# Reordering of the transposes, the first accumulation step and the hand-over from the low product pass to the high one in a raw-semaphore graph layer

A Trainium2 kernel in raw Bass, reviewed for correctness before it was run.

## The reference

~~~python
import numpy as np
import jax
import jax.numpy as jnp
def _softmax(x, axis=-1):
    return jax.nn.softmax(x, axis=axis)
def _gelu(x):
    return jax.nn.gelu(x, approximate=True)
def _silu(x):
    return jax.nn.silu(x)
def _sigmoid(x):
    return jax.nn.sigmoid(x)
def _layernorm(x, axis=-1, eps=1e-05):
    m = jnp.mean(x, axis=axis, keepdims=True)
    v = jnp.var(x, axis=axis, keepdims=True)
    return (x - m) / jnp.sqrt(v + eps)
def _scatter_add(tgt, idx, src, axis=0):
    return tgt.at[idx].add(src)
def _segment_sum(src, seg, n):
    return jax.ops.segment_sum(src, seg, n)
kernel_name = 'mk_adj_preln_d1_adj_r2_f6f162'
def setup_inputs(seed: int=0):
    np.random.seed(seed)
    _w = jnp.asarray
    def _rec_inputs():
        import jax
        import jax.numpy as jnp
        _gk = jax.random.key(seed)
        x = 7.22e-05 + 1 * jax.random.normal(jax.random.fold_in(_gk, 1), (1354, 512), jnp.float32)
        _a = jax.random.bernoulli(jax.random.fold_in(_gk, 2), 0.00295421, (1354, 1354))
        _a = jnp.logical_or(_a, jnp.swapaxes(_a, -1, -2))
        _a = jnp.logical_or(_a, jnp.eye(1354, dtype=bool))
        _af = _a.astype(jnp.float32)
        _d = jnp.maximum(_af.sum(-1), 1.0) ** (-0.5)
        _af = _af * _d[..., :, None] * _d[..., None, :]
        adj = _af
        return (x, adj)
    x, adj = _rec_inputs()
    def _L0_gnn_setup():
        import jax, jax.numpy as jnp
        import numpy as np
        N = 4096
        D = 512
        def adjacent_mat(adj):
            adj = adj + jnp.eye(adj.shape[0], dtype=adj.dtype)
            deg = jnp.sum(adj, axis=1)
            dinv = jnp.where(deg > 0, deg ** (-0.5), 0.0).astype(adj.dtype)
            return dinv[:, None] * adj * dinv[None, :]
        key = jax.random.key(seed)
        k1, k2 = jax.random.split(key)
        x = jax.random.normal(k1, (N, D), dtype=jnp.float32)
        Coefficient2 = 1e-08 * jnp.ones((N, N), dtype=jnp.float32)
        A = jax.random.uniform(k2, (N, N), dtype=jnp.float32)
        return {'x': x, 'Coefficient2': Coefficient2, 'A': A}
    _L0_gnn_all = _L0_gnn_setup()
    _L0_gnn_in = {k: v for k, v in _L0_gnn_all.items() if k in ()}
    del _L0_gnn_all
    return {'x': x, 'adj': adj}
def reference(x, adj):
    import jax
    import jax.numpy as jnp
    def _L0_gnn_ref(x, Coefficient2, A):
        import jax, jax.numpy as jnp
        import numpy as np
        N = 4096
        D = 512
        def adjacent_mat(adj):
            adj = adj + jnp.eye(adj.shape[0], dtype=adj.dtype)
            deg = jnp.sum(adj, axis=1)
            dinv = jnp.where(deg > 0, deg ** (-0.5), 0.0).astype(adj.dtype)
            return dinv[:, None] * adj * dinv[None, :]
        A_c = jax.lax.stop_gradient(A)
        adj = adjacent_mat((A_c + A_c.T) * 0.5)
        y = Coefficient2 @ adj
        y = y @ x
        return y
    h = jnp.maximum(_layernorm(x, axis=-1), 0.0)
    x = x + _L0_gnn_ref(h, adj, adj)
    return x
_drawn_inputs = setup_inputs
def setup_inputs(seed=0):
    import zlib
    import numpy as np
    out = dict(_drawn_inputs(seed))
    spreads = {}
    factors = {}
    for name, (base, spread) in spreads.items():
        noise = np.random.default_rng([zlib.crc32(name.encode()), seed]).standard_normal(out[name].shape)
        drawn = base * np.exp(spread * noise) if base else spread * noise
        out[name] = jnp.asarray(drawn.astype(out[name].dtype))
    for name, factor in factors.items():
        out[name] = (out[name] * factor).astype(out[name].dtype)
    return out
~~~

## The kernel before

This version passed the check below.

~~~python
import concourse.bass as bass
from concourse import mybir
from contextlib import ExitStack
WARM_UP = 0
CFG = ([0, 2, 2] + [1] * 8, 1, 2, 3)
def graph_layer(nc: bass.Bass, x: bass.AP, A: bass.AP, out: bass.AP):
    f32 = mybir.dt.float32
    f32r = mybir.dt.float32r
    ALU = mybir.AluOpType
    ACT = mybir.ActivationFunctionType
    AX = mybir.AxisListType
    P = 128
    N, D = x.shape
    NB = -(-N // P)
    TAIL = N - (NB - 1) * P
    T64 = 64
    LO = 6
    HALVES = ((0, LO), (LO, NB))
    NHI = NB - LO
    NSEQ = NHI + NB
    SLOTS = 4
    EPS = 1e-5
    ACT_G, DVE_A, DVE_B, DVE_C = CFG
    TINY = 1.1754943508222875e-38
    SECOND = [*range(LO, NB - 2), NB - 1, NB - 2]
    TAIL_AT = SECOND.index(NB - 1)
    def size(i):
        return TAIL if i == NB - 1 else P
    def end(i):
        return min(i * P, N)
    CUTS = ((0, 4), (4, 6), (6, 9), (9, NB))
    GROUPS = [[(max(a, n), b) for a, b in CUTS if b > n] for n in range(NB)]
    FIRST = [sum(len(g) for g in GROUPS[:n]) for n in range(NB + 1)]
    below = [max(a, n + 1) < b for n in range(NB) for a, b in GROUPS[n]]
    BELOW = [sum(below[:q]) for q in range(len(below) + 1)]
    LOW = [FIRST[n] + sum(b <= LO for a, b in GROUPS[n]) for n in range(NB)]
    PARTS = [len(GROUPS[0])] + [1 + FIRST[n + 1] - LOW[n] + (n > LO) for n in range(1, NB)]
    EARLY = FIRST[2]
    PLACES = {4: (0, 5, 10, 15), 3: (0, 6, 12), 2: (0, 6), 1: (0,)}
    LATE = (1, 2, 6, 10, 14, 17)
    DUP = P - TAIL
    MIX = 3 * TAIL - P
    X, Y = NB - 1, NB
    def chunk(s, half):
        return NB - 1 if s == half == 0 else NB + 2 * s + half
    def step_chunk(k):
        return k if k < NB - 1 else NB
    ctx = ExitStack()
    with ctx:
        def sb(name, shape, dt):
            return ctx.enter_context(nc.sbuf_tensor(name, shape, dt))
        def sem(name):
            return ctx.enter_context(nc.semaphore(name))
        def next_offset():
            return -(-nc.sbuf_base // 32) * 32
        def at(name, shape, dt, offset):
            return nc.alloc_sbuf_tensor_at(name, shape, dt, offset=offset)
        z_at = next_offset()
        sb("zone_z", [P, NB * 2 * D], f32)
        g_at = next_offset()
        sb("zone_g", [P, NB * 2 * D], f32)
        lo_bytes = (NB + 1) * LO * P * 4
        A_lo = at("A_lo", [P, NB + 1, LO * P], f32, z_at)
        x_in = at("x_in", [P, 2, D], f32, z_at + lo_bytes)
        xr = at("xr", [P, 2, D], f32, z_at + lo_bytes + 2 * D * 4)
        z = at("z", [P, NB, 2, D], f32r, z_at)
        g = at("g", [P, NB, 2, D], f32r, g_at)
        x_res = at("x_res", [P, NB, D], f32, g_at)
        y_out = at("y_out", [P, NB, D], f32, g_at + NB * D * 4)
        A_hi = sb("A_hi", [P, NB + 1, N - LO * P], f32)
        AT = sb("AT", [P, NB + 1, N], f32)
        ring = sb("ring", [P, SLOTS, 2, LO * P], f32r)
        rest_tail = sb("rest_tail", [P, D], f32r)
        minus_rests = sb("minus_rests", [P, 1], f32)
        ident = sb("ident", [P, P], f32)
        neg_half = sb("neg_half", [P, 2], f32)
        stats = sb("stats", [P, NB, 6], f32)
        moments = sb("moments", [P, NB, 2], f32)
        sums = sb("sums", [P, NB, 4], f32)
        degree = sb("degree", [P, NB], f32)
        positive = sb("positive", [P, NB], f32)
        base = sb("base", [P, NB, 2], f32)
        power = sb("power", [P, NB, 2], f32)
        g_scale = sb("g_scale", [P, NB], f32)
        z_scale = sb("z_scale", [P, NB], f32)
        bank = [ctx.enter_context(nc.psum_tensor(f"bank{b}", [P, D], f32)) for b in range(8)]
        load_lo = [sem(f"load_lo{n}") for n in range(LO)]
        load_hi = [sem(f"load_hi{n}") for n in range(NB - 1)]
        x_done = [sem(f"x_done{n}") for n in range(NB)]
        res_done = sem("res_done")
        tail_lo_done = sem("tail_lo_done")
        tail_hi_done = sem("tail_hi_done")
        tail_at_done = sem("tail_at_done")
        tail_g_done = sem("tail_g_done")
        tail_z_done = sem("tail_z_done")
        minus_ones = sem("minus_ones")
        minus_ready = sem("minus_ready")
        out_done = sem("out_done")
        ident_zero = sem("ident_zero")
        ident_ready = sem("ident_ready")
        exponent_ready = sem("exponent_ready")
        row_transposed = sem("row_transposed")
        col_transposed = sem("col_transposed")
        row_stored = sem("row_stored")
        at_stored = sem("at_stored")
        eye_added = sem("eye_added")
        c_added = sem("c_added")
        r_added = sem("r_added")
        heads = sem("heads")
        rests = sem("rests")
        chunk_used = sem("chunk_used")
        sums_ready = sem("sums_ready")
        stats_ready = sem("stats_ready")
        moments_ready = sem("moments_ready")
        var_ready = sem("var_ready")
        xr_ready = sem("xr_ready")
        degree_ready = sem("degree_ready")
        base_ready = sem("base_ready")
        power_ready = sem("power_ready")
        scale_ready = sem("scale_ready")
        g_head = sem("g_head")
        g_ready = sem("g_ready")
        z_scale_ready = sem("z_scale_ready")
        z_head = sem("z_head")
        drained = sem("drained")
        def S_blocks(rows, i0, i1):
            if i1 <= LO:
                return A_lo[:, rows, i0 * P:end(i1)]
            return A_hi[:, rows, i0 * P - LO * P:end(i1) - LO * P]
        def slots_of(s):
            return [chunk(s, half) % SLOTS for half in range(2)]
        def column(s):
            i = SECOND[s] if s < NHI else s - NHI
            cols = size(i)
            if s < NHI:
                return (lambda ks, r: A_hi[0:r, ks, (i - LO) * P:(i - LO) * P + cols]), cols
            return (lambda ks, r: AT[0:r, ks, i * P:i * P + cols]), cols
        LAST_IN = [max(q for q in range(EARLY) if (q + 3) % 4 == pair) for pair in range(LO // 2)]
        def group_banks(q):
            pair = 3 if q >= EARLY else (q + 3) % 4
            return bank[2 * pair], bank[2 * pair + 1]
        steps = [(n, j, FIRST[n] + j, a, b) for n in range(NB) for j, (a, b) in enumerate(GROUPS[n])]
        NQ = len(steps)
        def groups_of(n):
            return [s for s in steps if s[0] == n]
        full = (NB - 1) * P
        TAIL_PARTS = ((0, T64), (T64, TAIL))
        def row_block(n, i0, i1):
            return S_blocks(n, i0, i1), A[n * P:(n + 1) * P, i0 * P:end(i1)]
        def column_block(n, i0, i1):
            return (S_blocks(slice(i0, i1), n, n + 1),
                    A[i0 * P:i1 * P, n * P:(n + 1) * P].rearrange("(k p) c -> p k c", p=P))
        def tail_rows(i0, i1):
            return [(S_blocks(NB - 1, i0, i1)[p0:p1], A[full + p0:full + p1, i0 * P:end(i1)])
                    for p0, p1 in TAIL_PARTS]
        def loads_lo(n):
            found = [row_block(n, n, LO)]
            if n + 1 < LO:
                found.append(column_block(n, n + 1, LO))
            return found
        def loads_hi(n):
            found = [row_block(n, max(n, LO), NB)]
            if n + 1 < NB - 1:
                found.append(column_block(n, max(n + 1, LO), NB - 1))
            if n == 0:
                found += tail_rows(0, 2)
            if n == 2:
                found += tail_rows(2, LO) + tail_rows(LO, NB)
            return found
        block = ctx.enter_context(nc.Block())
        @block.sync
        def _(sp):
            for n in range(NB - 1):
                if n < LO:
                    for dst, src in loads_lo(n):
                        sp.dma_start(dst, src).then_inc(load_lo[n], 16)
                for dst, src in loads_hi(n):
                    sp.dma_start(dst, src).then_inc(load_hi[n], 16)
                if n < 2:
                    sp.dma_start(x_in[:, n, :], x[n * P:(n + 1) * P, :]).then_inc(x_done[n], 16)
            def repeat_tail(t, done):
                for dst, block, src in ((slice(TAIL, P), X, slice(0, DUP)), (slice(0, T64), Y, slice(0, T64)),
                                        (slice(T64, TAIL), Y, slice(T64, TAIL)),
                                        (slice(TAIL, MIX), Y, slice(DUP, TAIL))):
                    sp.dma_start(t[dst, block, :], t[src, X, :]).then_inc(done, 16)
            sp.wait_ge(r_added, BELOW[FIRST[LO]])
            repeat_tail(A_lo, tail_lo_done)
            sp.wait_ge(c_added, NQ)
            sp.wait_ge(r_added, BELOW[NQ])
            sp.wait_ge(sums_ready, NB - 1 - LO)
            repeat_tail(A_hi, tail_hi_done)
            sp.wait_ge(g_ready, NB)
            sp.dma_start(g[TAIL:P, NB - 1, 0, :].bitcast(f32),
                         rest_tail[0:DUP, :].bitcast(f32)).then_inc(tail_g_done, 16)
            sp.dma_start(g[TAIL:MIX, NB - 1, 1, :].bitcast(f32),
                         rest_tail[DUP:TAIL, :].bitcast(f32)).then_inc(tail_g_done, 16)
            sp.wait_ge(row_stored, NQ)
            sp.wait_ge(at_stored, BELOW[NQ])
            repeat_tail(AT, tail_at_done)
            sp.wait_ge(drained, TAIL_AT + 1)
            sp.dma_start(z[TAIL:P, NB - 1, 0, :].bitcast(f32),
                         rest_tail[0:DUP, :].bitcast(f32)).then_inc(tail_z_done, 16)
            sp.dma_start(z[TAIL:MIX, NB - 1, 1, :].bitcast(f32),
                         rest_tail[DUP:TAIL, :].bitcast(f32)).then_inc(tail_z_done, 16)
            sp.wait_ge(chunk_used, chunk(NHI, 0))
            sp.dma_start(x_res[:, 0:NB - 1, :], x[0:full, :].rearrange("(k p) d -> p k d", p=P)
                         ).then_inc(res_done, 16)
            for p0, p1 in TAIL_PARTS:
                sp.dma_start(x_res[p0:p1, NB - 1, :], x[full + p0:full + p1, :]).then_inc(res_done, 16)
            with sp.Fori(0, NB - 1) as m:
                sp.wait_ge(drained, NHI + 1 + m)
                sp.dma_start(out[bass.ds(m * P, P), :], y_out[:, bass.ds(m, 1), :].rearrange("p o d -> p (o d)")
                             ).then_inc(out_done, 16)
            sp.wait_ge(drained, NSEQ)
            for p0, p1 in TAIL_PARTS:
                sp.dma_start(out[full + p0:full + p1, :], y_out[p0:p1, NB - 1, :]).then_inc(out_done, 16)
            sp.wait_ge(out_done, (NB + 1) * 16)
        @block.gpsimd
        def _(pool):
            nc.gpsimd.memset(ident[:], 0.0).then_inc(ident_zero, 1)
            nc.gpsimd.memset(neg_half[:], -0.5).then_inc(exponent_ready, 1)
            pool.wait_ge(ident_zero, 1)
            nc.gpsimd.affine_select(out=ident[:], in_=ident[:], compare_op=ALU.not_equal, fill=1.0, base=0,
                                    pattern=[[-1, P]], channel_multiplier=1).then_inc(ident_ready, 1)
            nc.gpsimd.memset(minus_rests[:], -1.0).then_inc(minus_ones, 1)
            pool.wait_ge(minus_ones, 1)
            nc.gpsimd.affine_select(out=minus_rests[:], in_=minus_rests[:], compare_op=ALU.is_gt, fill=0.0,
                                    base=TAIL, pattern=[[0, 1]], channel_multiplier=-1).then_inc(minus_ready, 1)
            pool.wait_ge(exponent_ready, 1)
            def add_columns(n, groups):
                for _, _, q, a, b in groups:
                    a = max(a, n + 1)
                    if a >= b:
                        continue
                    pool.wait_ge(at_stored, BELOW[q + 1])
                    parts = []
                    if b > a and min(b, NB - 1) > a:
                        parts.append((P, slice(a, min(b, NB - 1))))
                    if b == NB:
                        parts.append((TAIL, slice(NB - 1, NB)))
                    for r, ks in parts:
                        blocks = S_blocks(ks, n, n + 1)[0:r]
                        last = nc.gpsimd.tensor_tensor(blocks, blocks, AT[0:r, ks, n * P:(n + 1) * P], ALU.add)
                    last.then_inc(r_added, 1)
            def powers(n):
                r = size(n)
                pool.wait_ge(var_ready, n + 1)
                pool.wait_ge(base_ready, n + 1)
                nc.gpsimd.tensor_tensor(power[0:r, n, :], base[0:r, n, :], neg_half[0:r, :],
                                        ALU.pow).then_inc(power_ready, 1)
            add_columns(0, groups_of(0)[:2])
            powers(0)
            add_columns(0, groups_of(0)[2:])
            add_columns(1, groups_of(1))
            for n in range(1, NB):
                powers(n)
                if n + 1 < NB:
                    add_columns(n + 1, groups_of(n + 1))
        @block.scalar
        def _(act):
            def store_row(n, _, q, a, b):
                act.wait_ge(row_transposed, q + 1)
                nc.scalar.copy(AT[0:size(n), n, a * P:end(b)],
                               group_banks(q)[0][0:size(n), 0:end(b) - a * P]).then_inc(row_stored, 1)
            def store_column(n, _, q, a, b):
                a2, full_end = max(a, n + 1), min(b, NB - 1)
                if a2 >= b:
                    return
                act.wait_ge(col_transposed, BELOW[q + 1])
                blocks = group_banks(q)[1][:, :].rearrange("p (k c) -> p k c", c=P)
                if full_end > a2:
                    last = nc.scalar.copy(AT[:, a2:full_end, n * P:(n + 1) * P],
                                          blocks[:, a2 - a:full_end - a, :])
                if b == NB:
                    last = nc.scalar.copy(AT[0:TAIL, NB - 1, n * P:(n + 1) * P], blocks[0:TAIL, NB - 1 - a, :])
                last.then_inc(at_stored, 1)
            def store_group(*group):
                store_row(*group)
                store_column(*group)
            def head_lo(n):
                r, c = P, step_chunk(n)
                act.wait_ge(c_added, LOW[n])
                if n > 0:
                    act.wait_ge(r_added, BELOW[FIRST[n]])
                if n == NB - 1:
                    act.wait_ge(tail_lo_done, 64)
                if c >= SLOTS:
                    act.wait_ge(chunk_used, c - SLOTS + 1)
                nc.scalar.activation(ring[0:r, c % SLOTS, 0, :], A_lo[0:r, n, :], ACT.Copy,
                                     accum_out=sums[0:r, n, 0:1] if n > 0 else None).then_inc(heads, 1)
            def sum_below(n):
                r, w = size(n), (n - LO) * P
                nc.scalar.activation(A_hi[0:r, n, 0:w], A_hi[0:r, n, 0:w], ACT.Copy,
                                     accum_out=sums[0:r, n, PARTS[n] - 1:PARTS[n]]).then_inc(sums_ready, 1)
            def head_g(n):
                r = size(n)
                act.wait_ge(scale_ready, n + 1)
                for part in (0,) if n < NB - 1 else (0, 1):
                    nc.scalar.activation(g[0:r, n, part, :], xr[0:r, n % 2, :], ACT.Copy,
                                         scale=g_scale[0:r, n:n + 1]).then_inc(g_head, 1)
                if n + 2 < NB:
                    for p0, p1 in ((0, P),) if n + 2 < NB - 1 else TAIL_PARTS:
                        act.dma_start(x_in[p0:p1, n % 2, :], x[(n + 2) * P + p0:(n + 2) * P + p1, :]
                                      ).then_inc(x_done[n + 2], 16)
            low, high = groups_of(0)[:2], groups_of(0)[2:]
            for group in low:
                store_group(*group)
            for group in high:
                store_row(*group)
            head_lo(0)
            for group in high:
                store_column(*group)
            others = groups_of(1)[2:]
            for group in groups_of(1)[:2]:
                store_group(*group)
            head_g(0)
            for group in others:
                store_group(*group)
            def head_half(c, slot, half, source, cols):
                k0, k1 = HALVES[half]
                act.wait_ge(chunk_used, c - SLOTS + 1)
                v = ring[:, slot, 0, 0:(k1 - k0) * P].rearrange("p (k c) -> p k c", c=P)
                nc.scalar.copy(v[:, :, 0:cols], source(slice(k0, k1), P)).then_inc(heads, 1)
            def head_of(s, halves=(0, 1)):
                for half in halves:
                    head_half(chunk(s, half), slots_of(s)[half], half, *column(s))
            for n in range(1, NB):
                if n == NB - 1:
                    head_of(0, (0,))
                head_lo(n)
                if n > LO:
                    sum_below(n)
                todo = groups_of(n + 1) if n + 1 < NB else []
                for group in todo[:ACT_G[n]]:
                    store_group(*group)
                head_g(n)
                for group in todo[ACT_G[n]:]:
                    store_group(*group)
            act.wait_ge(sums_ready, NB - 1 - LO)
            act.wait_ge(tail_hi_done, 64)
            head_of(0, (1,))
            head_of(1)
            def z_evac(i, src):
                r = size(i)
                for part in (0,) if i < NB - 1 else (0, 1):
                    nc.scalar.activation(z[0:r, i, part, :], src[0:r, :], ACT.Copy,
                                         scale=z_scale[0:r, i:i + 1]).then_inc(z_head, 1)
            act.wait_ge(chunk_used, NB + 1)
            act.wait_ge(rests, NB + 1)
            act.wait_ge(g_ready, NB)
            act.wait_ge(z_scale_ready, 1)
            for i in range(LO):
                z_evac(i, bank[i])
            for s in range(2, 2 + NHI):
                if s == NHI:
                    act.wait_ge(tail_at_done, 64)
                head_of(s)
                act.wait_ge(chunk_used, chunk(s - 2, 2))
                z_evac(SECOND[s - 2], bank[6 + (s - 2) % 2])
            with act.Fori(0, (NSEQ - 1 - (2 + NHI)) // 2) as it:
                for odd in range(2):
                    s0 = 2 + NHI + odd
                    for half in range(2):
                        head_half(chunk(s0, half) + 4 * it, slots_of(s0)[half], half,
                                  lambda ks, r: AT[0:r, ks, bass.ds((s0 - NHI + 2 * it) * P, P)], P)
            head_of(NSEQ - 1)
        @block.vector
        def _(dve):
            def statistics(n):
                r = size(n)
                dve.wait_ge(x_done[n], 16 if n < NB - 1 else 32)
                nc.vector.bn_stats(stats[0:r, n, :], x_in[0:r, n % 2, :]).then_inc(stats_ready, 1)
            def mean_and_variance(n):
                r = size(n)
                dve.wait_ge(stats_ready, n + 1)
                nc.vector.bn_aggr(moments[0:r, n, :], stats[0:r, n, :]).then_inc(moments_ready, 1)
            def centre(n):
                r = size(n)
                dve.wait_ge(moments_ready, n + 1)
                nc.vector.tensor_scalar(base[0:r, n, 0:1], moments[0:r, n, 1:2], EPS, None,
                                        ALU.add).then_inc(var_ready, 1)
                nc.vector.tensor_scalar(xr[0:r, n % 2, :], x_in[0:r, n % 2, :], moments[0:r, n, 0:1], 0.0,
                                        ALU.subtract, ALU.max).then_inc(xr_ready, 1)
            def add_group(n, _, q, a, b):
                r = size(n)
                dve.wait_ge(row_stored, q + 1)
                if a == n:
                    diag = S_blocks(n, n, n + 1)[0:r]
                    nc.vector.scalar_tensor_tensor(out=diag, in0=ident[0:r, 0:r], scalar=2.0, in1=diag,
                                                   op0=ALU.mult, op1=ALU.add).then_inc(eye_added, 1)
                    dve.wait_ge(eye_added, n + 1)
                blocks = S_blocks(n, a, b)[0:r]
                if b <= LO and n > 0:
                    last = nc.vector.tensor_tensor(blocks, blocks, AT[0:r, n, a * P:end(b)], ALU.add)
                else:
                    part = 1 + q - LOW[n] if n > 0 else q
                    last = nc.vector.scalar_tensor_tensor(out=blocks, in0=blocks, scalar=1.0,
                                                          in1=AT[0:r, n, a * P:end(b)], op0=ALU.mult, op1=ALU.add,
                                                          accum_out=sums[0:r, n, part:part + 1])
                last.then_inc(c_added, 1)
            def degrees(n):
                r = size(n)
                if n > 0:
                    dve.wait_ge(heads, step_chunk(n) + 1)
                dve.wait_ge(c_added, FIRST[n + 1])
                if n > LO:
                    dve.wait_ge(sums_ready, n - LO)
                nc.vector.reduce_sum(degree[0:r, n:n + 1], sums[0:r, n, 0:PARTS[n]], AX.X).then_inc(degree_ready, 1)
                dve.wait_ge(degree_ready, n + 1)
                nc.vector.tensor_scalar(positive[0:r, n:n + 1], degree[0:r, n:n + 1], 0.0, None, ALU.is_gt)
                nc.vector.tensor_scalar(base[0:r, n, 1:2], degree[0:r, n:n + 1], 0.5, TINY,
                                        ALU.mult, ALU.max).then_inc(base_ready, 1)
            def mixed_tail(dst, head, source):
                return nc.vector.scalar_tensor_tensor(out=dst, in0=head, scalar=minus_rests[0:MIX, :], in1=source,
                                                      op0=ALU.mult, op1=ALU.add)
            def rest_lo(n):
                c = step_chunk(n)
                dve.wait_ge(heads, c + 1)
                if n < NB - 1:
                    nc.vector.tensor_tensor(ring[:, c % SLOTS, 1, :], A_lo[:, n, :],
                                            ring[:, c % SLOTS, 0, :].bitcast(f32), ALU.subtract).then_inc(rests, 1)
                else:
                    mixed_tail(ring[0:MIX, c % SLOTS, 1, :], ring[0:MIX, c % SLOTS, 0, :].bitcast(f32),
                               A_lo[0:MIX, Y, :]).then_inc(rests, 1)
            def scale_g(n):
                r = size(n)
                dve.wait_ge(power_ready, n + 1)
                dve.wait_ge(base_ready, n + 1)
                nc.vector.tensor_scalar(g_scale[0:r, n:n + 1], power[0:r, n, 1:2], positive[0:r, n:n + 1],
                                        power[0:r, n, 0:1], ALU.mult, ALU.mult).then_inc(scale_ready, 1)
            def rest_g(n):
                r = size(n)
                dve.wait_ge(g_head, n + 1)
                dst = g[0:r, n, 1, :] if n < NB - 1 else rest_tail[0:TAIL, :]
                nc.vector.scalar_tensor_tensor(out=dst, in0=xr[0:r, n % 2, :],
                                               scalar=g_scale[0:r, n:n + 1], in1=g[0:r, n, 0, :].bitcast(f32),
                                               op0=ALU.mult, op1=ALU.subtract).then_inc(g_ready, 1)
            def rest_half(c, slot, half, source, cols):
                k0, k1 = HALVES[half]
                dve.wait_ge(heads, c + 1)
                v = ring[:, slot, :, 0:(k1 - k0) * P].rearrange("p t (k c) -> p t k c", c=P)
                kf = min(k1, NB - 1)
                last = nc.vector.tensor_tensor(v[:, 1, 0:kf - k0, 0:cols], source(slice(k0, kf), P),
                                               v[:, 0, 0:kf - k0, 0:cols].bitcast(f32), ALU.subtract)
                if k1 == NB:
                    last = mixed_tail(v[0:MIX, 1, kf - k0, 0:cols], v[0:MIX, 0, kf - k0, 0:cols].bitcast(f32),
                                      source(Y, MIX))
                last.then_inc(rests, 1)
            def rest_of(s, halves=(0, 1)):
                for half in halves:
                    rest_half(chunk(s, half), slots_of(s)[half], half, *column(s))
            dve.wait_ge(ident_ready, 1)
            dve.wait_ge(minus_ready, 1)
            todo = groups_of(0)
            for group in todo[:2]:
                add_group(*group)
            statistics(0)
            mean_and_variance(0)
            centre(0)
            for group in todo[2:]:
                add_group(*group)
            degrees(0)
            rest_lo(0)
            scale_g(0)
            rest_g(0)
            todo = groups_of(1)
            for group in todo:
                add_group(*group)
            statistics(1)
            mean_and_variance(1)
            centre(1)
            for n in range(1, NB):
                if n == NB - 1:
                    rest_of(0, (0,))
                degrees(n)
                rest_lo(n)
                scale_g(n)
                todo = groups_of(n + 1) if n + 1 < NB else []
                for group in todo[:DVE_A]:
                    add_group(*group)
                rest_g(n)
                if n + 1 < NB:
                    for group in todo[DVE_A:DVE_B]:
                        add_group(*group)
                    statistics(n + 1)
                    for group in todo[DVE_B:DVE_C]:
                        add_group(*group)
                    mean_and_variance(n + 1)
                    for group in todo[DVE_C:]:
                        add_group(*group)
                    centre(n + 1)
            nc.vector.scalar_tensor_tensor(out=z_scale[:, 0:NB - 1], in0=power[:, 0:NB - 1, 1], scalar=0.5,
                                           in1=positive[:, 0:NB - 1], op0=ALU.mult, op1=ALU.mult)
            nc.vector.scalar_tensor_tensor(out=z_scale[0:TAIL, NB - 1:], in0=power[0:TAIL, NB - 1:, 1], scalar=0.5,
                                           in1=positive[0:TAIL, NB - 1:], op0=ALU.mult,
                                           op1=ALU.mult).then_inc(z_scale_ready, 1)
            def z_rest(i, src, so_far):
                r = size(i)
                dst = z[0:r, i, 1, :]
                if i == NB - 1:
                    dve.wait_ge(tail_g_done, 32)
                    dst = rest_tail[0:r, :]
                dve.wait_ge(z_head, so_far)
                last = nc.vector.scalar_tensor_tensor(out=dst, in0=src[0:r, :],
                                                      scalar=z_scale[0:r, i:i + 1],
                                                      in1=z[0:r, i, 0, :].bitcast(f32),
                                                      op0=ALU.mult, op1=ALU.subtract)
                return last
            rest_of(0, (1,))
            rest_of(1)
            for i in range(LO):
                z_rest(i, bank[i], i + 1)
            for s in range(2, 2 + NHI):
                rest_of(s)
                z_rest(SECOND[s - 2], bank[6 + (s - 2) % 2],
                       LO + s - 1 + (s - 2 >= TAIL_AT)).then_inc(drained, 1)
            dve.wait_ge(res_done, 48)
            def result(m, slot, r=P):
                dst = y_out[0:r, bass.ds(m, 1), :].rearrange("p o d -> p (o d)")
                res = x_res[0:r, bass.ds(m, 1), :].rearrange("p o d -> p (o d)")
                nc.vector.tensor_tensor(dst, bank[slot][0:r, :], res,
                                        ALU.add).then_inc(drained, 1)
            with dve.Fori(0, (NSEQ - 1 - (2 + NHI)) // 2) as it:
                for odd in range(2):
                    s0 = 2 + NHI + odd
                    for half in range(2):
                        rest_half(chunk(s0, half) + 4 * it, slots_of(s0)[half], half,
                                  lambda ks, r: AT[0:r, ks, bass.ds((s0 - NHI + 2 * it) * P, P)], P)
                    dve.wait_ge(chunk_used, chunk(s0 - 2, 2) + 4 * it)
                    result(odd + 2 * it, 6 + (s0 - 2) % 2)
            rest_of(NSEQ - 1)
            for s in range(NSEQ - 3, NSEQ):
                dve.wait_ge(chunk_used, chunk(s, 2))
                result(s - NHI, 6 + s % 2, size(s - NHI))
        @block.tensor
        def _(pe):
            def groups_stored(q):
                pe.wait_ge(row_stored, q)
                pe.wait_ge(at_stored, BELOW[q])
            def transpose_group(n, _, q, a, b):
                before = q if q >= EARLY else q - 3
                if b <= LO:
                    pe.wait_ge(load_lo[n], 16 * len(loads_lo(n)))
                elif n < NB - 1:
                    pe.wait_ge(load_hi[n], 16 * len(loads_hi(n)))
                row_bank, col_bank = group_banks(q)
                r = size(n)
                if max(a, n + 1) < b:
                    if before > 0:
                        pe.wait_ge(at_stored, BELOW[before])
                    for i in range(max(a, n + 1), b):
                        o = (i - a) * P
                        last = nc.tensor.transpose(col_bank[0:size(i), o:o + r], S_blocks(n, i, i + 1)[0:r],
                                                   ident[0:r, 0:r])
                    last.then_inc(col_transposed, 1)
                if before > 0:
                    pe.wait_ge(row_stored, before)
                for i in range(a, b):
                    o = (i - a) * P
                    last = nc.tensor.transpose(row_bank[0:r, o:o + size(i)], S_blocks(i, n, n + 1)[0:size(i)],
                                               ident[0:size(i), 0:size(i)])
                last.then_inc(row_transposed, 1)
            def product(dst, slot, b, m, rhs, r, parts, first, final):
                stationary = ring[0:r, slot, parts[0], b * P:b * P + m]
                return nc.tensor.matmul(dst, stationary, rhs[0:r, parts[1], :], start=first, stop=final)
            pe.wait_ge(ident_ready, 1)
            for _ in range(WARM_UP):
                nc.tensor.matmul(bank[0][:, 0:P], ident[:], ident[:], start=True, stop=True)
            for group in groups_of(0) + groups_of(1)[:2]:
                transpose_group(*group)
            def step(k):
                c = step_chunk(k)
                if k == 0:
                    todo = dict(zip(LATE, groups_of(1)[2:] + groups_of(2)))
                elif k + 2 < NB:
                    todo = dict(zip(PLACES[len(groups_of(k + 2))], groups_of(k + 2)))
                else:
                    todo = {}
                if k == 0:
                    order = [(i + j, part, 0) for i in range(0, LO, 2) for part in range(2) for j in range(2)]
                    order += [(i, 0, 1) for i in range(LO)]
                    pe.wait_ge(heads, 1)
                    pe.wait_ge(g_head, 1)
                elif k < NB - 1:
                    order = [(i, *parts) for i in range(LO) for parts in ((0, 0), (0, 1), (1, 0))]
                    pe.wait_ge(rests, c + 1)
                    pe.wait_ge(g_ready, k + 1)
                else:
                    order = [(i, *parts) for i in range(LO) for parts in ((0, 0), (1, 1))]
                    pe.wait_ge(rests, c + 1)
                    pe.wait_ge(g_head, NB + 1)
                    pe.wait_ge(tail_g_done, 32)
                seen = [0] * LO
                for at_product, (i, part, g_part) in enumerate(order):
                    if k == 0 and at_product == 2:
                        pe.wait_ge(rests, 1)
                    if k == 0 and at_product == 2 * LO:
                        pe.wait_ge(g_ready, 1)
                    if k == 0 and (part, g_part) == (0, 0):
                        groups_stored(LAST_IN[i // 2] + 1)
                    rows = MIX if k == NB - 1 and part == 1 else P
                    last = product(bank[i][:, :], c % SLOTS, i, P, g[:, k], rows, (part, g_part),
                                   k == 0 and seen[i] == 0, k == NB - 1 and seen[i] == 1)
                    seen[i] += 1
                    if at_product == len(order) - 1:
                        last.then_inc(chunk_used, 1)
                    if at_product in todo:
                        transpose_group(*todo[at_product])
            def output_half(c, slot, half, acc, m, operand):
                pe.wait_ge(rests, c + 1)
                for k in range(*HALVES[half]):
                    if k < NB - 1:
                        if operand is z and k == NB - 2:
                            pe.wait_ge(drained, NHI)
                        for parts in ((0, 0), (0, 1), (1, 0)):
                            last = product(bank[acc][0:m, :], slot, k - HALVES[half][0], m, operand[:, k], P,
                                           parts, k == 0 and parts == (0, 0), False)
                    else:
                        if operand is z:
                            pe.wait_ge(tail_z_done, 32)
                        for parts, rows in (((0, 0), P), ((1, 1), MIX)):
                            last = product(bank[acc][0:m, :], slot, k - HALVES[half][0], m, operand[:, k], rows,
                                           parts, False, parts == (1, 1))
                last.then_inc(chunk_used, 1)
            for k in range(NB - 1):
                step(k)
            groups_stored(NQ)
            for s in range(NHI):
                for half in range(2):
                    if s >= 2 and half == 0:
                        pe.wait_ge(drained, s - 1)
                    output_half(chunk(s, half), slots_of(s)[half], half, 6 + s % 2, size(SECOND[s]), g)
                    if s == half == 0:
                        step(NB - 1)
            pe.wait_ge(drained, NHI - 1)
            with pe.Fori(0, (NB - 1) // 2) as it:
                for odd in range(2):
                    s0 = NHI + odd
                    pe.wait_ge(drained, s0 - 1 + 2 * it)
                    for half in range(2):
                        output_half(chunk(s0, half) + 4 * it, slots_of(s0)[half], half, 6 + s0 % 2, P, z)
            pe.wait_ge(drained, NSEQ - 2)
            for half in range(2):
                output_half(chunk(NSEQ - 1, half), slots_of(NSEQ - 1)[half], half, 6 + (NSEQ - 1) % 2, TAIL, z)
def kernel(x, adj):
    import numpy as np
    import concourse.bacc as bacc
    from concourse.bass_utils import run_bass_kernel_spmd
    nc = bacc.Bacc("TRN2", target_bir_lowering=False, num_devices=1)
    arrays, args = {}, []
    for name, a in (("x", x), ("adj", adj)):
        a = np.ascontiguousarray(a)
        arrays[f"in_{name}_dram"] = a
        args.append(nc.dram_tensor(f"in_{name}_dram", a.shape, mybir.dt.from_np(a.dtype), kind="ExternalInput").ap())
    shape = arrays["in_x_dram"].shape
    args.append(nc.dram_tensor("out_dram", shape, mybir.dt.float32, kind="ExternalOutput").ap())
    graph_layer(nc, *args)
    r = run_bass_kernel_spmd(nc, [arrays], core_ids=[0])
    return r.results[0]["out_dram"]
~~~

## The change

The change keeps TensorE busier at both ends of the low pass. All eight groups of rows 0 and 1 are transposed up front, row transposes come before column transposes, and step 0 runs all head products before the rest products. Both halves of the first high-column sequence now become chunks 10 and 11, ahead of the last low step, which becomes chunk 12. This lets TensorE work on the high sequence while the tail row's scale and duplicated rows are still being prepared.

~~~diff
--- before.py
+++ after.py
@@ -1,8 +1,12 @@
 import concourse.bass as bass
 from concourse import mybir
 from contextlib import ExitStack
 WARM_UP = 0
+T1 = 4
+XF = 0
+ORD = 0
+WARM2 = 0
 CFG = ([0, 2, 2] + [1] * 8, 1, 2, 3)
 def graph_layer(nc: bass.Bass, x: bass.AP, A: bass.AP, out: bass.AP):
     f32 = mybir.dt.float32
     f32r = mybir.dt.float32r
@@ -36,16 +40,16 @@
     LOW = [FIRST[n] + sum(b <= LO for a, b in GROUPS[n]) for n in range(NB)]
     PARTS = [len(GROUPS[0])] + [1 + FIRST[n + 1] - LOW[n] + (n > LO) for n in range(1, NB)]
     EARLY = FIRST[2]
     PLACES = {4: (0, 5, 10, 15), 3: (0, 6, 12), 2: (0, 6), 1: (0,)}
-    LATE = (1, 2, 6, 10, 14, 17)
+    LATE = (8, 11, 14, 17)
     DUP = P - TAIL
     MIX = 3 * TAIL - P
     X, Y = NB - 1, NB
     def chunk(s, half):
-        return NB - 1 if s == half == 0 else NB + 2 * s + half
+        return NB - 1 + half if s == 0 else NB + 2 * s + half
     def step_chunk(k):
-        return k if k < NB - 1 else NB
+        return k if k < NB - 1 else NB + 1
     ctx = ExitStack()
     with ctx:
         def sb(name, shape, dt):
             return ctx.enter_context(nc.sbuf_tensor(name, shape, dt))
@@ -173,11 +177,13 @@
             for n in range(NB - 1):
                 if n < LO:
                     for dst, src in loads_lo(n):
                         sp.dma_start(dst, src).then_inc(load_lo[n], 16)
+                if n < XF:
+                    sp.dma_start(x_in[:, n, :], x[n * P:(n + 1) * P, :]).then_inc(x_done[n], 16)
                 for dst, src in loads_hi(n):
                     sp.dma_start(dst, src).then_inc(load_hi[n], 16)
-                if n < 2:
+                if XF <= n < 2:
                     sp.dma_start(x_in[:, n, :], x[n * P:(n + 1) * P, :]).then_inc(x_done[n], 16)
             def repeat_tail(t, done):
                 for dst, block, src in ((slice(TAIL, P), X, slice(0, DUP)), (slice(0, T64), Y, slice(0, T64)),
                                         (slice(T64, TAIL), Y, slice(T64, TAIL)),
@@ -326,8 +332,10 @@
                     head_half(chunk(s, half), slots_of(s)[half], half, *column(s))
             for n in range(1, NB):
                 if n == NB - 1:
                     head_of(0, (0,))
+                    act.wait_ge(tail_hi_done, 64)
+                    head_of(0, (1,))
                 head_lo(n)
                 if n > LO:
                     sum_below(n)
                 todo = groups_of(n + 1) if n + 1 < NB else []
@@ -336,18 +344,16 @@
                 head_g(n)
                 for group in todo[ACT_G[n]:]:
                     store_group(*group)
             act.wait_ge(sums_ready, NB - 1 - LO)
-            act.wait_ge(tail_hi_done, 64)
-            head_of(0, (1,))
             head_of(1)
             def z_evac(i, src):
                 r = size(i)
                 for part in (0,) if i < NB - 1 else (0, 1):
                     nc.scalar.activation(z[0:r, i, part, :], src[0:r, :], ACT.Copy,
                                          scale=z_scale[0:r, i:i + 1]).then_inc(z_head, 1)
-            act.wait_ge(chunk_used, NB + 1)
-            act.wait_ge(rests, NB + 1)
+            act.wait_ge(chunk_used, NB + 2)
+            act.wait_ge(rests, NB + 2)
             act.wait_ge(g_ready, NB)
             act.wait_ge(z_scale_ready, 1)
             for i in range(LO):
                 z_evac(i, bank[i])
@@ -383,8 +389,9 @@
                                         ALU.subtract, ALU.max).then_inc(xr_ready, 1)
             def add_group(n, _, q, a, b):
                 r = size(n)
                 dve.wait_ge(row_stored, q + 1)
+                dve.wait_ge(col_transposed, BELOW[q + 1])
                 if a == n:
                     diag = S_blocks(n, n, n + 1)[0:r]
                     nc.vector.scalar_tensor_tensor(out=diag, in0=ident[0:r, 0:r], scalar=2.0, in1=diag,
                                                    op0=ALU.mult, op1=ALU.add).then_inc(eye_added, 1)
@@ -470,9 +477,9 @@
             mean_and_variance(1)
             centre(1)
             for n in range(1, NB):
                 if n == NB - 1:
-                    rest_of(0, (0,))
+                    rest_of(0)
                 degrees(n)
                 rest_lo(n)
                 scale_g(n)
                 todo = groups_of(n + 1) if n + 1 < NB else []
@@ -505,9 +512,8 @@
                                                       scalar=z_scale[0:r, i:i + 1],
                                                       in1=z[0:r, i, 0, :].bitcast(f32),
                                                       op0=ALU.mult, op1=ALU.subtract)
                 return last
-            rest_of(0, (1,))
             rest_of(1)
             for i in range(LO):
                 z_rest(i, bank[i], i + 1)
             for s in range(2, 2 + NHI):
@@ -538,48 +544,52 @@
                 pe.wait_ge(row_stored, q)
                 pe.wait_ge(at_stored, BELOW[q])
             def transpose_group(n, _, q, a, b):
                 before = q if q >= EARLY else q - 3
+                if before > 0:
+                    pe.wait_ge(row_stored, before)
                 if b <= LO:
                     pe.wait_ge(load_lo[n], 16 * len(loads_lo(n)))
                 elif n < NB - 1:
                     pe.wait_ge(load_hi[n], 16 * len(loads_hi(n)))
                 row_bank, col_bank = group_banks(q)
                 r = size(n)
+                for i in range(a, b):
+                    o = (i - a) * P
+                    last = nc.tensor.transpose(row_bank[0:r, o:o + size(i)], S_blocks(i, n, n + 1)[0:size(i)],
+                                               ident[0:size(i), 0:size(i)])
+                last.then_inc(row_transposed, 1)
                 if max(a, n + 1) < b:
                     if before > 0:
                         pe.wait_ge(at_stored, BELOW[before])
                     for i in range(max(a, n + 1), b):
                         o = (i - a) * P
                         last = nc.tensor.transpose(col_bank[0:size(i), o:o + r], S_blocks(n, i, i + 1)[0:r],
                                                    ident[0:r, 0:r])
                     last.then_inc(col_transposed, 1)
-                if before > 0:
-                    pe.wait_ge(row_stored, before)
-                for i in range(a, b):
-                    o = (i - a) * P
-                    last = nc.tensor.transpose(row_bank[0:r, o:o + size(i)], S_blocks(i, n, n + 1)[0:size(i)],
-                                               ident[0:size(i), 0:size(i)])
-                last.then_inc(row_transposed, 1)
             def product(dst, slot, b, m, rhs, r, parts, first, final):
                 stationary = ring[0:r, slot, parts[0], b * P:b * P + m]
                 return nc.tensor.matmul(dst, stationary, rhs[0:r, parts[1], :], start=first, stop=final)
             pe.wait_ge(ident_ready, 1)
             for _ in range(WARM_UP):
                 nc.tensor.matmul(bank[0][:, 0:P], ident[:], ident[:], start=True, stop=True)
-            for group in groups_of(0) + groups_of(1)[:2]:
+            for group in groups_of(0) + groups_of(1)[:T1]:
                 transpose_group(*group)
             def step(k):
                 c = step_chunk(k)
                 if k == 0:
-                    todo = dict(zip(LATE, groups_of(1)[2:] + groups_of(2)))
+                    todo = dict(zip(LATE, groups_of(1)[T1:] + groups_of(2)))
                 elif k + 2 < NB:
                     todo = dict(zip(PLACES[len(groups_of(k + 2))], groups_of(k + 2)))
                 else:
                     todo = {}
                 if k == 0:
                     order = [(i + j, part, 0) for i in range(0, LO, 2) for part in range(2) for j in range(2)]
                     order += [(i, 0, 1) for i in range(LO)]
+                    if ORD == 0:
+                        order = [(i, *parts) for parts in ((0, 0), (1, 0), (0, 1)) for i in range(LO)]
+                    for _ in range(WARM2):
+                        nc.tensor.matmul(bank[6][:, 0:P], ident[:], ident[:], start=True, stop=True)
                     pe.wait_ge(heads, 1)
                     pe.wait_ge(g_head, 1)
                 elif k < NB - 1:
                     order = [(i, *parts) for i in range(LO) for parts in ((0, 0), (0, 1), (1, 0))]
@@ -587,13 +597,11 @@
                     pe.wait_ge(g_ready, k + 1)
                 else:
                     order = [(i, *parts) for i in range(LO) for parts in ((0, 0), (1, 1))]
                     pe.wait_ge(rests, c + 1)
-                    pe.wait_ge(g_head, NB + 1)
-                    pe.wait_ge(tail_g_done, 32)
                 seen = [0] * LO
                 for at_product, (i, part, g_part) in enumerate(order):
-                    if k == 0 and at_product == 2:
+                    if k == 0 and at_product == (2 if ORD else LO):
                         pe.wait_ge(rests, 1)
                     if k == 0 and at_product == 2 * LO:
                         pe.wait_ge(g_ready, 1)
                     if k == 0 and (part, g_part) == (0, 0):
@@ -617,8 +625,11 @@
                                            parts, k == 0 and parts == (0, 0), False)
                     else:
                         if operand is z:
                             pe.wait_ge(tail_z_done, 32)
+                        else:
+                            pe.wait_ge(g_head, NB + 1)
+                            pe.wait_ge(tail_g_done, 32)
                         for parts, rows in (((0, 0), P), ((1, 1), MIX)):
                             last = product(bank[acc][0:m, :], slot, k - HALVES[half][0], m, operand[:, k], rows,
                                            parts, False, parts == (1, 1))
                 last.then_inc(chunk_used, 1)
@@ -629,10 +640,10 @@
                 for half in range(2):
                     if s >= 2 and half == 0:
                         pe.wait_ge(drained, s - 1)
                     output_half(chunk(s, half), slots_of(s)[half], half, 6 + s % 2, size(SECOND[s]), g)
-                    if s == half == 0:
-                        step(NB - 1)
+                if s == 0:
+                    step(NB - 1)
             pe.wait_ge(drained, NHI - 1)
             with pe.Fori(0, (NB - 1) // 2) as it:
                 for odd in range(2):
                     s0 = NHI + odd
~~~

## The check

The check is the build for the chip, then a run in the instruction-level simulator with its race detector on. The run must end, and the outputs must be finite and agree with the reference within bounds. The ways it can end:

A. it passes
B. a data race: two accesses to the same memory (SBUF, PSUM or DRAM) that nothing orders, a PSUM bank conflict among them
C. a semaphore race: a wait that different increments can meet, or an increment or clear that is not ordered with a wait and can change what the wait sees
D. deadlock or hang: instructions wait on each other for ever, whether the build finds the cycle, the simulator stops, or the run times out
E. NaN or inf turns up in an output or on the way
F. wrong values: finite, but they differ from the reference by more than the check allows
G. a read of memory that was never written or still holds another tile's data, or an access out of bounds
H. the build refuses the kernel: no space, an operand or instruction that the hardware rules do not allow, or a check of the builder such as low-precision accumulation
I. the chip stops the program with an error

## The review, before the run

Constants: N=1354 gives NB=11, TAIL=74, LO=6, NHI=5, NQ=30, BELOW[30]=26, FIRST[2]=8.

**Transposes before the diagonal and row adds.** Row transposes now precede column transposes, so `row_stored` no longer implies that the column transposes have read row n. The added `dve.wait_ge(col_transposed, BELOW[q + 1])` restores that order before VectorE overwrites `S_blocks(n, a, b)`. GpSimd waits on `at_stored`. ScalarE signals it after `store_row` has waited for `row_transposed`, so both reads are done. Safe.

**PSUM banks.** Groups 0 to 7 use pairs 3,0,1,2,3,0,1,2. Reuse in group q waits `row_stored` ≥ q-3 before the row bank and `at_stored` ≥ BELOW[q-3] before the column bank. Groups 2 and 3 need `head_lo(0)` before their columns are stored. That needs only `c_added` ≥ 2, so transposing all eight groups before `step(0)` cannot stall. Safe.

**Step 0.** The order is 18 products: head, rest, then g rest. `rests` is waited at product 6 and `g_ready` at product 12. `groups_stored(LAST_IN[i // 2] + 1)` with 6, 7 and 8 guards banks 0 to 5 at their first product. LATE has four places for the four groups of row 2. `seen[i] == 0` still starts each bank. Safe.

**Chunk numbers.** chunk(0,0)=10, chunk(0,1)=11, step_chunk(10)=12 and chunk(1,0)=13 leave no hole. ScalarE, VectorE and TensorE all take 10, 11, 12 in that order. chunk(0,2)=12 is right for bank 6. The z evacuation waits 13 on `chunk_used` and on `rests`, which covers the last low step and the last read of A_lo. Slot reuse needs `chunk_used` ≥ 8 for chunk 11 and ≥ 9 for chunk 12. Safe.

**g tail.** The waits on `g_head` ≥ 12 and `tail_g_done` ≥ 32 move into `output_half`, which now runs before step 10. The later step inherits them. Safe taken alone.

**The tail copy of A_hi.** This place deserves the least trust. ScalarE at n=10 now runs:
- `head_of(0, (0,))`
- `act.wait_ge(tail_hi_done, 64)`
- `head_of(0, (1,))`
- `head_lo(n)`
- `sum_below(n)`

`tail_hi_done` is raised only by the SP queue's `repeat_tail(A_hi, tail_hi_done)`. Just before that call stands the unchanged `sp.wait_ge(sums_ready, NB - 1 - LO)`, which waits for 4.

The only increment of `sums_ready` is in `sum_below(n)`, called under `if n > LO`, so for n = 7, 8, 9 and 10. When ScalarE reaches the new wait it has run three of them, so `sums_ready` is 3. The fourth, `sum_below(10)`, lies behind the wait in ScalarE's own stream. SP waits for ScalarE's fourth sum, and ScalarE waits for SP's copies. No other engine raises either semaphore.

SP's earlier waits do not mask this. `c_added` reaches 30 because VectorE adds group 29 in its n=9 iteration, and `r_added` reaches 26. SP therefore arrives at the `sums_ready` wait and stays there.

The rest follows:
- VectorE's `rest_of(0)` waits for `heads` ≥ 12 and sees 11, so `degrees(10)` never runs.
- GpSimd's `powers(10)` waits for `base_ready` 11.
- TensorE's `output_half(chunk(0, 1), ...)` waits for `rests` 12.

In the old order the `tail_hi_done` wait came after the n loop, behind `sum_below(10)`. The SP wait also had a purpose, because `sum_below(10)` rewrites row block 10 of A_hi in place and the copies read that block.

**Numerics and shapes.** Operand shapes and dtypes are unchanged. Product order only permutes fp32 additions. XF=0 and WARM2=0 add no code.

Nothing found earlier in the run races or reads unwritten memory, so the stall should be the first failure.

Chances: A 2%, B 2%, C 1%, D 93%, E 0%, F 1%, G 1%, H 0%, I 0%.

Forecast: D

## The result

The version deadlocked.

~~~text
DeadlockException: Deadlock detected!
simulate(): machine quiescent with 32 timeline(s) still parked — deadlock:
  core 0 I-105: parked on SemWait { wait: SyncWait { sync_type: semaphore, id: 149, ant_name: Some("sums_ready"), wait_mode: sem_ge_imm, wait_value: Some(4), wait_reg: None }, receive_overhead_ns: 0 }
  core 0 I-1512: parked on DeviceAcquire { device: Engine { engine: PE, component: WAIT_STAGE }, role: OTHER, parts: DeviceParts { mask: 65535, mode: 0 } }
  core 0 I-1512: parked on SemWait { wait: SyncWait { sync_type: semaphore, id: 147, ant_name: Some("rests"), wait_mode: sem_ge_imm, wait_value: Some(12), wait_reg: None }, receive_overhead_ns: 29 }
  core 0 I-1513: parked on DeviceAcquire { device: Engine { engine: PE, component: WAIT_STAGE }, role: OTHER, parts: DeviceParts { mask: 65535, mode: 0 } }
  core 0 I-1514: parked on DeviceAcquire { device: Engine { engine: PE, component: WAIT_STAGE }, role: OTHER, parts: DeviceParts { mask: 65535, mode: 0 } }
  core 0 I-1515: parked on DeviceAcquire { device: Engine { engine: PE, component: WAIT_STAGE }, role: OTHER, parts: DeviceParts { mask: 65535, mode: 0 } }
  core 0 I-1516: parked on DeviceAcquire { device: Engine { engine: PE, component: WAIT_STAGE }, role: OTHER, parts: DeviceParts { mask: 65535, mode: 0 } }
  core 0 I-1517: parked on DeviceAcquire { device: Engine { engine: PE, component: WAIT_STAGE }, role: OTHER, parts: DeviceParts { mask: 65535, mode: 0 } }
  core 0 I-1518: parked on DeviceAcquire { device: Engine { engine: PE, component: WAIT_STAGE }, role: OTHER, parts: DeviceParts { mask: 65535, mode: 0 } }
  core 0 I-1519: parked on DeviceAcquire { device: Engine { engine: PE, component: WAIT_STAGE }, role: OTHER, parts: DeviceParts { mask: 65535, mode: 0 } }
  core 0 I-1824: parked on DeviceAcquire { device: Engine { engine: Pool, component: WAIT_STAGE }, role: OTHER, parts: DeviceParts { mask: 65535, mode: 0 } }
  core 0 I-257: parked on SemWait { wait: SyncWait { sync_type: semaphore, id: 155, ant_name: Some("base_ready"), wait_mode: sem_ge_imm, wait_value: Some(11), wait_reg: None }, receive_overhead_ns: 35 }
  core 0 I-452: parked on SemWait { wait: SyncWait { sync_type: semaphore, id: 129, ant_name: Some
~~~

## The repair

A later version passed the same check. Against the failing version:

~~~diff
--- before.py
+++ after.py
@@ -296,6 +296,7 @@
                                      accum_out=sums[0:r, n, 0:1] if n > 0 else None).then_inc(heads, 1)
             def sum_below(n):
                 r, w = size(n), (n - LO) * P
+                act.wait_ge(r_added, BELOW[FIRST[n]])
                 nc.scalar.activation(A_hi[0:r, n, 0:w], A_hi[0:r, n, 0:w], ACT.Copy,
                                      accum_out=sums[0:r, n, PARTS[n] - 1:PARTS[n]]).then_inc(sums_ready, 1)
             def head_g(n):
@@ -332,11 +333,12 @@
                     head_half(chunk(s, half), slots_of(s)[half], half, *column(s))
             for n in range(1, NB):
                 if n == NB - 1:
+                    sum_below(n)
                     head_of(0, (0,))
                     act.wait_ge(tail_hi_done, 64)
                     head_of(0, (1,))
                 head_lo(n)
-                if n > LO:
+                if LO < n < NB - 1:
                     sum_below(n)
                 todo = groups_of(n + 1) if n + 1 < NB else []
                 for group in todo[:ACT_G[n]]:
~~~

## Which parts matter

Each of these was run through the same check:

- only the part of the repair at lines 299 to 299 (from `nc.scalar.activation(A_hi[0:r, n, 0:w], A_hi[0:r, n, 0:w], ACT.Copy,`) of the failing version: deadlocked, as before
- only the part of the repair at lines 335 to 335 (from `head_of(0, (0,))`) of the failing version: failed with a data race ("RaceCondition: Single-core race (core 0) / WRITE(A_hi) without proper synchronization with prior op READ(A_hi) which is Activation instruction #101, but this WRITE is only synchronized with Activation instructions through #99. / Prior Instruction I-454 : ACT TensorCopy wait:S[chunk_used]>=8 out=[dt.float32r@ring_set+4608:[[6144, 128], [1, 640]]] in=[dt.float32@A_hi_set+3516:[[7032, 128], [586, 5], [1, 128]]]  update:S[heads]++1")
- only the part of the repair at lines 339 to 339 (from `if n > LO:`) of the failing version: deadlocked, as before
- the repair without its part at lines 299 to 299 (from `nc.scalar.activation(A_hi[0:r, n, 0:w], A_hi[0:r, n, 0:w], ACT.Copy,`) of the failing version: passed the check
- the repair without its part at lines 335 to 335 (from `head_of(0, (0,))`) of the failing version: deadlocked, as before
- the repair without its part at lines 339 to 339 (from `if n > LO:`) of the failing version: failed with a data race ("RaceCondition: Single-core race (core 0) / WRITE(A_hi) without proper synchronization with prior op READ(A_hi) which is Activation instruction #101, but this WRITE is only synchronized with Activation instructions through #99. / Prior Instruction I-458 : ACT TensorCopy wait:S[chunk_used]>=8 out=[dt.float32r@ring_set+4608:[[6144, 128], [1, 640]]] in=[dt.float32@A_hi_set+3516:[[7032, 128], [586, 5], [1, 128]]]  update:S[heads]++1")

## Why

The cause is a wait that the change moved forward in ScalarE's stream. In the trip with `n == NB - 1` the changed order is `head_of(0, (0,))`, `act.wait_ge(tail_hi_done, 64)`, `head_of(0, (1,))`, `head_lo(n)`, then `sum_below(n)` under `if n > LO:`. In SP's stream the order, which the change left alone, is `sp.wait_ge(sums_ready, NB - 1 - LO)` and then `repeat_tail(A_hi, tail_hi_done)`.

With NB=11 and LO=6, SP waits for 4. Only `sum_below` raises `sums_ready`, at n = 7, 8, 9 and 10. At its new wait in trip n=10, ScalarE has issued three of these. The fourth stands behind that wait, and the copies that would release the wait stand behind SP's wait for the fourth. The two engines therefore wait for each other for ever. Before the change, ScalarE's wait stood after the whole n loop, so all four sums preceded it.

The message fits:
- I-105 is parked on `sums_ready` with value 4, which is SP's wait. VectorE's `degrees(10)` and ScalarE's wait after the loop ask for the same value, but both stand behind the points where those engines stop.
- The last printed line is cut after semaphore id 129. The printed ids follow the order in which the semaphores are made: `rests` 147, `sums_ready` 149, `base_ready` 155. Counting back 20 names from `sums_ready` makes 129 `tail_hi_done`, ScalarE's wait.
- I-1512 on PE waits for `rests` 12, which is `output_half` for chunk 11. VectorE cannot supply it, because chunk 11's head is behind ScalarE's wait.
- I-257 waits for `base_ready` 11, which is `powers(10)`. `degrees(10)` stands behind `rest_of(0)` on VectorE.

The last two are consequences of the cycle, not parts of it.

The cure has two parts that go together. The added `sum_below(n)` at line 335 runs the fourth sum before the wait, so SP can pass 4 and issue the copies. The guard `if LO < n < NB - 1:` at line 339 removes the old call, so the block is not summed twice. The runs decide this:
- With both and without line 299, the check passes.
- Without line 335 it deadlocks. With the guard present `sum_below(10)` never runs at all and `sums_ready` stops at 3.
- With line 335 but without the guard, the deadlock is gone and a race takes its place. The second `sum_below(10)` rewrites row block 10 of `A_hi` while the ScalarE copy of chunk 11 is a reader. That copy starts at offset 3516 = 6 × 586 and takes 5 blocks of 128 columns, so blocks 6 to 10. Nothing orders the later write after it.

The moved sum is a cure and does not merely silence the check. The cycle no longer exists, and SP's wait still keeps the copies behind the in-place rewrite.

Line 299, `act.wait_ge(r_added, BELOW[FIRST[n]])`, has nothing to do with this fault. For n below 10 it repeats the wait in `head_lo(n)`, which runs first. For n = 10 a chain already exists in the code. GpSimd's `add_columns(9, ...)` precedes `powers(9)`, `scale_g(9)` waits for that power, and `head_g(9)` waits for `scale_ready` before ScalarE reaches `sum_below(10)`. The pass without line 299 agrees with this.

The evidence does not show VectorE's parked line, because the message is cut. Dropping SP's `sums_ready` wait instead was not run. By the code, ScalarE's `tail_hi_done` wait would then put the rewrite of block 10 after the copies, but `sum_below(10)` would still follow the chunk 11 copy with nothing ordering the two, as in the race above.

## On a chip

The program would hang on a chip too: the cycle is in the kernel's own semaphore waits, as the code shows. The Trainium skill's page "Debugging Trainium Hangs" lists an unsatisfiable set of semaphore waits among the causes of hangs and says that an execute which outlives the timeout is reported as `NRT_TIMEOUT` or as status 1204. No chip run is shown.

## The review in hindsight

The forecast and the cause were right. The deciding step was to list ScalarE's calls at n=10 in order and then ask what the raiser of `tail_hi_done` waits for: "SP waits for ScalarE's fourth sum, and ScalarE waits for SP's copies." Counting `sums_ready` as 3 against the wanted 4 closed it.

Closing off SP's earlier waits was also useful, because it showed that SP really reaches the `sums_ready` wait. The predicted stalls on `rests` 12 and `base_ready` 11 both appear in the message. The remark that `sum_below(10)` rewrites block 10 in place points to why a repair should move the sum: left behind the chunk 11 copy, that rewrite races with it. The review did not mention this race, which the deadlock hides. The printed evidence contradicts none of its steps.

## What to carry to other kernels

When a wait moves earlier in an engine's stream, find the instruction that raises its semaphore, list every wait in front of that instruction, and check that none needs, directly or through another engine, an increment that now lies behind the moved wait. Compare counts with real loop bounds, since three increments against a wait for four is enough to stop every engine. When the repair moves an in-place pass forward, remove the old call as well: here leaving both turned the deadlock into a race between a write and an earlier read on the same engine.
